# DLRM tower: alternating six and seven one-hot lookups by chunk parity, with a reworked start-up order and pad clearing moved to GpSimd

A Trainium2 kernel in raw Bass, reviewed for correctness before it was run.

## The reference

~~~python
import numpy as np
import jax
import jax.numpy as jnp
def _softmax(x, axis=-1):
    return jax.nn.softmax(x, axis=axis)
def _gelu(x):
    return jax.nn.gelu(x, approximate=True)
def _silu(x):
    return jax.nn.silu(x)
def _sigmoid(x):
    return jax.nn.sigmoid(x)
def _layernorm(x, axis=-1, eps=1e-05):
    m = jnp.mean(x, axis=axis, keepdims=True)
    v = jnp.var(x, axis=axis, keepdims=True)
    return (x - m) / jnp.sqrt(v + eps)
def _scatter_add(tgt, idx, src, axis=0):
    return tgt.at[idx].add(src)
def _segment_sum(src, seg, n):
    return jax.ops.segment_sum(src, seg, n)
kernel_name = 'mk_dlrm_tower_d1_rec_r8_2b71e3'
def setup_inputs(seed: int=0):
    np.random.seed(seed)
    _w = jnp.asarray
    def _rec_inputs():
        import jax
        import jax.numpy as jnp
        _tk = jax.random.key(seed)
        ids = jnp.stack([jax.random.randint(jax.random.fold_in(_tk, 200 + f), (2048,), 0, v, jnp.int32) for f, v in enumerate([1000, 1000, 125000, 1250, 1000, 12500, 12500, 12500, 1000, 1000, 1000, 12500, 1000, 1250, 12500, 12500, 1000, 1250, 12500, 1000, 12500, 1000, 12500, 1250, 1000, 1000])], axis=1)
        tbl_0 = 0.05 * jax.random.normal(jax.random.fold_in(_tk, 500 + 0), (1000, 128), jnp.float32)
        tbl_1 = 0.05 * jax.random.normal(jax.random.fold_in(_tk, 500 + 1), (1000, 128), jnp.float32)
        tbl_2 = 0.05 * jax.random.normal(jax.random.fold_in(_tk, 500 + 2), (125000, 128), jnp.float32)
        tbl_3 = 0.05 * jax.random.normal(jax.random.fold_in(_tk, 500 + 3), (1250, 128), jnp.float32)
        tbl_4 = 0.05 * jax.random.normal(jax.random.fold_in(_tk, 500 + 4), (1000, 128), jnp.float32)
        tbl_5 = 0.05 * jax.random.normal(jax.random.fold_in(_tk, 500 + 5), (12500, 128), jnp.float32)
        tbl_6 = 0.05 * jax.random.normal(jax.random.fold_in(_tk, 500 + 6), (12500, 128), jnp.float32)
        tbl_7 = 0.05 * jax.random.normal(jax.random.fold_in(_tk, 500 + 7), (12500, 128), jnp.float32)
        tbl_8 = 0.05 * jax.random.normal(jax.random.fold_in(_tk, 500 + 8), (1000, 128), jnp.float32)
        tbl_9 = 0.05 * jax.random.normal(jax.random.fold_in(_tk, 500 + 9), (1000, 128), jnp.float32)
        tbl_10 = 0.05 * jax.random.normal(jax.random.fold_in(_tk, 500 + 10), (1000, 128), jnp.float32)
        tbl_11 = 0.05 * jax.random.normal(jax.random.fold_in(_tk, 500 + 11), (12500, 128), jnp.float32)
        tbl_12 = 0.05 * jax.random.normal(jax.random.fold_in(_tk, 500 + 12), (1000, 128), jnp.float32)
        tbl_13 = 0.05 * jax.random.normal(jax.random.fold_in(_tk, 500 + 13), (1250, 128), jnp.float32)
        tbl_14 = 0.05 * jax.random.normal(jax.random.fold_in(_tk, 500 + 14), (12500, 128), jnp.float32)
        tbl_15 = 0.05 * jax.random.normal(jax.random.fold_in(_tk, 500 + 15), (12500, 128), jnp.float32)
        tbl_16 = 0.05 * jax.random.normal(jax.random.fold_in(_tk, 500 + 16), (1000, 128), jnp.float32)
        tbl_17 = 0.05 * jax.random.normal(jax.random.fold_in(_tk, 500 + 17), (1250, 128), jnp.float32)
        tbl_18 = 0.05 * jax.random.normal(jax.random.fold_in(_tk, 500 + 18), (12500, 128), jnp.float32)
        tbl_19 = 0.05 * jax.random.normal(jax.random.fold_in(_tk, 500 + 19), (1000, 128), jnp.float32)
        tbl_20 = 0.05 * jax.random.normal(jax.random.fold_in(_tk, 500 + 20), (12500, 128), jnp.float32)
        tbl_21 = 0.05 * jax.random.normal(jax.random.fold_in(_tk, 500 + 21), (1000, 128), jnp.float32)
        tbl_22 = 0.05 * jax.random.normal(jax.random.fold_in(_tk, 500 + 22), (12500, 128), jnp.float32)
        tbl_23 = 0.05 * jax.random.normal(jax.random.fold_in(_tk, 500 + 23), (1250, 128), jnp.float32)
        tbl_24 = 0.05 * jax.random.normal(jax.random.fold_in(_tk, 500 + 24), (1000, 128), jnp.float32)
        tbl_25 = 0.05 * jax.random.normal(jax.random.fold_in(_tk, 500 + 25), (1000, 128), jnp.float32)
        _rk = jax.random.fold_in(_tk, 7)
        r_dense_features = -0.000520686 + 1.00062 * jax.random.normal(jax.random.fold_in(_rk, 101), (2048, 128), jnp.float32)
        W_top1 = 0.0405887 * jax.random.normal(jax.random.fold_in(_tk, 801), (607, 512), jnp.float32)
        W_top2 = 0.0441942 * jax.random.normal(jax.random.fold_in(_tk, 802), (512, 256), jnp.float32)
        W_top3 = 0.0625 * jax.random.normal(jax.random.fold_in(_tk, 803), (256, 1), jnp.float32)
        b_top1 = jnp.zeros((512,), jnp.float32)
        b_top2 = jnp.zeros((256,), jnp.float32)
        return (r_dense_features, ids, tbl_0, tbl_1, tbl_2, tbl_3, tbl_4, tbl_5, tbl_6, tbl_7, tbl_8, tbl_9, tbl_10, tbl_11, tbl_12, tbl_13, tbl_14, tbl_15, tbl_16, tbl_17, tbl_18, tbl_19, tbl_20, tbl_21, tbl_22, tbl_23, tbl_24, tbl_25, W_top1, b_top1, W_top2, b_top2, W_top3)
    r_dense_features, ids, tbl_0, tbl_1, tbl_2, tbl_3, tbl_4, tbl_5, tbl_6, tbl_7, tbl_8, tbl_9, tbl_10, tbl_11, tbl_12, tbl_13, tbl_14, tbl_15, tbl_16, tbl_17, tbl_18, tbl_19, tbl_20, tbl_21, tbl_22, tbl_23, tbl_24, tbl_25, W_top1, b_top1, W_top2, b_top2, W_top3 = _rec_inputs()
    def _L0_rec_setup():
        import jax, jax.numpy as jnp
        import numpy as np
        B, F, D = (2048, 26, 128)
        key = jax.random.key(seed)
        k1, k2 = jax.random.split(key)
        dense_features = jax.random.normal(k1, (B, D), dtype=jnp.float32)
        sparse_values = jax.random.normal(k2, (B, F, D), dtype=jnp.float32)
        return {'dense_features': dense_features, 'sparse_values': sparse_values}
    _L0_rec_all = _L0_rec_setup()
    _L0_rec_in = {k: v for k, v in _L0_rec_all.items() if k in ()}
    del _L0_rec_all
    return {'r_dense_features': r_dense_features, 'ids': ids, 'tbl_0': tbl_0, 'tbl_1': tbl_1, 'tbl_2': tbl_2, 'tbl_3': tbl_3, 'tbl_4': tbl_4, 'tbl_5': tbl_5, 'tbl_6': tbl_6, 'tbl_7': tbl_7, 'tbl_8': tbl_8, 'tbl_9': tbl_9, 'tbl_10': tbl_10, 'tbl_11': tbl_11, 'tbl_12': tbl_12, 'tbl_13': tbl_13, 'tbl_14': tbl_14, 'tbl_15': tbl_15, 'tbl_16': tbl_16, 'tbl_17': tbl_17, 'tbl_18': tbl_18, 'tbl_19': tbl_19, 'tbl_20': tbl_20, 'tbl_21': tbl_21, 'tbl_22': tbl_22, 'tbl_23': tbl_23, 'tbl_24': tbl_24, 'tbl_25': tbl_25, 'W_top1': W_top1, 'b_top1': b_top1, 'W_top2': W_top2, 'b_top2': b_top2, 'W_top3': W_top3}
def reference(r_dense_features, ids, tbl_0, tbl_1, tbl_2, tbl_3, tbl_4, tbl_5, tbl_6, tbl_7, tbl_8, tbl_9, tbl_10, tbl_11, tbl_12, tbl_13, tbl_14, tbl_15, tbl_16, tbl_17, tbl_18, tbl_19, tbl_20, tbl_21, tbl_22, tbl_23, tbl_24, tbl_25, W_top1, b_top1, W_top2, b_top2, W_top3):
    import jax
    import jax.numpy as jnp
    def _L0_rec_ref(dense_features, sparse_values):
        import jax, jax.numpy as jnp
        import numpy as np
        B, F, D = (2048, 26, 128)
        sd = jnp.einsum('bfd,bd->bf', sparse_values, dense_features)
        ss = jnp.einsum('bfd,bgd->bfg', sparse_values, sparse_values)
        iu, ju = jnp.triu_indices(F, k=1)
        pairs = ss[:, iu, ju]
        return jnp.concatenate([dense_features, sd, pairs], axis=1)
    e = jnp.stack([tbl_0[ids[:, 0]], tbl_1[ids[:, 1]], tbl_2[ids[:, 2]], tbl_3[ids[:, 3]], tbl_4[ids[:, 4]], tbl_5[ids[:, 5]], tbl_6[ids[:, 6]], tbl_7[ids[:, 7]], tbl_8[ids[:, 8]], tbl_9[ids[:, 9]], tbl_10[ids[:, 10]], tbl_11[ids[:, 11]], tbl_12[ids[:, 12]], tbl_13[ids[:, 13]], tbl_14[ids[:, 14]], tbl_15[ids[:, 15]], tbl_16[ids[:, 16]], tbl_17[ids[:, 17]], tbl_18[ids[:, 18]], tbl_19[ids[:, 19]], tbl_20[ids[:, 20]], tbl_21[ids[:, 21]], tbl_22[ids[:, 22]], tbl_23[ids[:, 23]], tbl_24[ids[:, 24]], tbl_25[ids[:, 25]]], axis=1)
    z = _L0_rec_ref(r_dense_features, e)
    z = z.reshape(z.shape[0], -1)
    h = jnp.concatenate([z, r_dense_features], axis=1)
    h = jnp.maximum(h @ W_top1 + b_top1, 0.0)
    h = jnp.maximum(h @ W_top2 + b_top2, 0.0)
    y = h @ W_top3
    return y
_drawn_inputs = setup_inputs
def setup_inputs(seed=0):
    import zlib
    import numpy as np
    out = dict(_drawn_inputs(seed))
    spreads = {'b_top1': (0.0, 0.1), 'b_top2': (0.0, 0.1)}
    factors = {}
    for name, (base, spread) in spreads.items():
        noise = np.random.default_rng([zlib.crc32(name.encode()), seed]).standard_normal(out[name].shape)
        drawn = base * np.exp(spread * noise) if base else spread * noise
        out[name] = jnp.asarray(drawn.astype(out[name].dtype))
    for name, factor in factors.items():
        out[name] = (out[name] * factor).astype(out[name].dtype)
    return out
~~~

## The kernel before

This version passed the check below.

~~~python
import concourse.bass as bass
from concourse import mybir
from concourse.alu_op_type import AluOpType as ALU
from contextlib import ExitStack
B, F, D = 2048, 26, 128
ROWS = [1000, 1000, 125000, 1250, 1000, 12500, 12500, 12500, 1000, 1000, 1000, 12500, 1000,
        1250, 12500, 12500, 1000, 1250, 12500, 1000, 12500, 1000, 12500, 1250, 1000, 1000]
N1, N2 = 512, 256
P = 128
NF = F + 1
SMALL = min(ROWS)
ONEHOT = [f for f in range(F) if ROWS[f] == SMALL][:7]
GATHERED = [f for f in range(F) if f not in ONEHOT]
NO, NG = len(ONEHOT), len(GATHERED)
CH = 256
TILES = CH // P
NCH = B // CH
Q = 4
NI = NF - 1
QS = CH // Q
UNITS = -(-NG // 2)
UNIT = [GATHERED[2 * u:2 * u + 2] for u in range(UNITS)]
RPP = 8
TP = SMALL // RPP
FS = 32
GPU = 8
GUNITS = QS // GPU
NJ = NF - 1
PAIRS = NF * (NF - 1) // 2
ZC = -(-PAIRS // P)
IDS = [(0, 4), (4, NO)]
ROWS_IN_DOTS = {1: 0, 4: 1, 7: 2}
ROWS_IN_LOOKUPS = {u: u + 3 for u in range(NO)}
LAYER2_AT, LAYER3_AT = 4, 6
WEIGHT_DMAS = ZC + 6
DMA = 16
def pair_runs():
    row, runs = 0, []
    for i in range(NF - 1):
        j = i
        while j < NJ:
            block, p0 = divmod(row, P)
            m = min(NJ - j, P - p0)
            runs.append((i, j, m, block, p0))
            row += m
            j += m
    return runs
RUNS = pair_runs()
Z_DMAS = len(RUNS) + 1
def dlrm_tower(nc, dense_t, idx, pair_idx, ids_t, tables, w1, b1, w2, b2, w3, y):
    fp32, fp32r, i32 = mybir.dt.float32, mybir.dt.float32r, mybir.dt.int32
    ACT = mybir.ActivationFunctionType
    dots_dram = nc.dram_tensor("dots_scratch", (2, NI, NJ, CH), fp32, kind="Internal").ap()
    dots_last = nc.dram_tensor("dots_last_scratch", (NI * NJ, CH), fp32, kind="Internal").ap()
    ctx = ExitStack()
    with ctx:
        def sb(name, shape, dt):
            return ctx.enter_context(nc.sbuf_tensor(name, shape, dt))
        def ps(name, shape, dt):
            return ctx.enter_context(nc.psum_tensor(name, shape, dt))
        def sem(name):
            return ctx.enter_context(nc.semaphore(name))
        feat = sb("feat", [P, 2, QS, Q, FS], fp32)
        table_hi = sb("table_hi", [P, NO, RPP * D], fp32r)
        table_lo = sb("table_lo", [P, NO, RPP * D], fp32r)
        onehot = sb("onehot", [P, 2, RPP, CH], fp32r)
        ids_bc = sb("ids_bc", [P, NO, CH], i32)
        rows = sb("rows", [P, UNITS, 2, TILES, D], fp32)
        dense_sb = sb("dense_sb", [P, 2, CH], fp32)
        pair_idx_sb = sb("pair_idx_sb", [P, ZC], i32)
        idx_sb = sb("idx_sb", [P, 2, NG * TILES], i32)
        dots = sb("dots", [P, 2, NJ * QS], fp32)
        zt = sb("zt", [P, ZC + 1, CH], fp32)
        w1_sb = sb("w1_sb", [P, ZC + 1, N1], fp32)
        w2_sb = sb("w2_sb", [P, N1 // P, N2], fp32)
        w3_sb = sb("w3_sb", [P, N2 // P], fp32)
        b1_sb = sb("b1_sb", [P, N1 // P], fp32)
        b2_sb = sb("b2_sb", [P, N2 // P], fp32)
        h1 = sb("h1", [P, N1 // P, CH], fp32)
        h2 = sb("h2", [P, N2 // P, CH], fp32)
        y_sb = sb("y_sb", [P, B // P], fp32)
        row_i = sb("row_i", [P, 1], i32)
        row_f = sb("row_f", [P, 1], fp32)
        ident = sb("ident", [P, P], fp32)
        ids_local = ids_bc[:].bitcast(fp32)
        diag = h1[:, 2, 0:P].bitcast(i32)
        w1_dense2 = h1[:, 0:2, :].rearrange("p a b -> p (a b)")
        feat1 = feat[:, 1].rearrange("p g q f -> p (g q f)")
        def raw_table(u):
            if u == 0:
                return dots[:, 0, 0:RPP * D]
            return feat1[:, (u - 1) * RPP * D:u * RPP * D]
        tr_ps = ps("tr_ps", [P, 2, CH], fp32)
        oh_ps = ps("oh_ps", [P, 512], fp32)
        dot_ps = ps("dot_ps", [P, 2, 2, 512], fp32)
        mlp_ps = ps("mlp_ps", [P, 2, 512], fp32)
        idx_loaded = [sem(f"idx_loaded{p}") for p in range(2)]
        ids_loaded = [sem(f"ids_loaded{j}") for j in range(len(IDS))]
        rows_loaded = [sem(f"rows_loaded{u}") for u in range(UNITS)]
        dense_loaded = [sem(f"dense_loaded{p}") for p in range(2)]
        table_loaded = [sem(f"table_loaded{u}") for u in range(NO)]
        pair_idx_loaded = sem("pair_idx_loaded")
        pairs_gathered = sem("pairs_gathered")
        last_stored = sem("last_stored")
        dense_out = sem("dense_out")
        weights_loaded = sem("weights_loaded")
        slot_free = sem("slot_free")
        pads_zeroed = sem("pads_zeroed")
        pads0_zeroed = sem("pads0_zeroed")
        iotas_made = sem("iotas_made")
        ids_shifted = sem("ids_shifted")
        row_f_made = sem("row_f_made")
        ident_made = sem("ident_made")
        hi_made = sem("hi_made")
        lo_made = sem("lo_made")
        w1_summed = sem("w1_summed")
        onehot_made = sem("onehot_made")
        transposed = sem("transposed")
        transposed_out = sem("transposed_out")
        looked_up = sem("looked_up")
        looked_up_out = sem("looked_up_out")
        dots_done = sem("dots_done")
        dots_out_act = sem("dots_out_act")
        dots_out_dve = sem("dots_out_dve")
        dots_stored = sem("dots_stored")
        z_loaded = sem("z_loaded")
        l1_done = sem("l1_done")
        h1_made = sem("h1_made")
        l2_done = sem("l2_done")
        h2_made = sem("h2_made")
        l3_done = sem("l3_done")
        y_made = sem("y_made")
        y_stored = sem("y_stored")
        def chunk(h, par):
            return 2 * h + par
        def feat_view(par, f0, nf, step):
            v = feat[:, par].rearrange("p g q f -> p f q g")
            return v[:, f0:f0 + step * (nf - 1) + 1:step]
        def dot_copy(par, v, q):
            p = slice(32 * q, 32 * q + NI)
            dst = dots[p, par, :].rearrange("p (j g) -> p g j", j=NJ)[:, v * GPU:(v + 1) * GPU, :]
            src = dot_ps[p, v % 2, :, 0:GPU // 2 * Q * NJ].rearrange("p k (g q j) -> p k g q j", q=Q, j=NJ)
            return dst.rearrange("p (k g) j -> p k g j", k=2), src[:, :, :, q, :]
        block = ctx.enter_context(nc.Block())
        @block.sync
        def _(sp):
            def load_idx(h, par):
                sp.dma_start(idx_sb[:, par, :], idx[bass.ds(chunk(h, par), 1)].rearrange("a p x -> (a p) x")
                             ).then_inc(idx_loaded[par], DMA)
            def load_ids(h, par, j):
                a, b = IDS[j]
                src = ids_t[bass.ds(chunk(h, par), 1), a:b, :].rearrange("a f b -> a (f b)")
                sp.dma_start(ids_bc[:, a:b, :].rearrange("p f b -> p (f b)"),
                             src.broadcast_to([P, (b - a) * CH])).then_inc(ids_loaded[j], DMA)
            def load_dense(h, par):
                sp.dma_start(dense_sb[:, par, :], dense_t[bass.ds(chunk(h, par), 1)].rearrange("a p b -> (a p) b")
                             ).then_inc(dense_loaded[par], DMA)
            def load_table(u):
                raw = raw_table(u)
                src = tables[ONEHOT[u]].rearrange("(r c) d -> r (c d)", c=RPP)
                sp.dma_start(raw[0:120], src[0:120]).then_inc(table_loaded[u], DMA)
                sp.dma_start(raw[120:TP], src[120:TP]).then_inc(table_loaded[u], DMA)
            def next_dense(h, par):
                n = chunk(h, par)
                if not (isinstance(n, int) and n == 0):
                    sp.wait_ge(dense_out, n)
                load_dense(*((h, 1) if par == 0 else (h + 1, 0)))
            def next_ids(h, par):
                for j in range(len(IDS)):
                    sp.wait_ge(onehot_made, (chunk(h, par) + 1) * NO + IDS[j][1])
                    load_ids(h + 1, par, j)
            def next_idx(h, par):
                sp.wait_ge(transposed, (chunk(h, par) + 1) * UNITS)
                load_idx(h + 1, par)
            def make_z(h, par, last=False):
                n = chunk(h, par)
                sp.wait_ge(dots_out_act, GUNITS * (n + 1))
                sp.wait_ge(dots_out_dve, GUNITS * (n + 1))
                dst = dots_last.rearrange("(i j) b -> i j b", j=NJ) if last else dots_dram[par]
                stored = last_stored if last else dots_stored
                for q in range(Q):
                    sp.dma_start(dst[:, :, q * QS:(q + 1) * QS],
                                 dots[32 * q:32 * q + NI, par, :].rearrange("p (j g) -> p j g", j=NJ)
                                 ).then_inc(stored, DMA)
                if not (isinstance(n, int) and n == 0):
                    sp.wait_ge(l1_done, N1 // P * n)
                sp.dma_start(zt[:, ZC, :], dense_t[bass.ds(n, 1)].rearrange("a p b -> (a p) b")
                             ).then_inc(z_loaded, DMA)
                if last:
                    return
                sp.wait_ge(dots_stored, Q * DMA * (n + 1))
                for i, j, m, block, p0 in RUNS:
                    sp.dma_start(zt[p0:p0 + m, block, :], dots_dram[par, i, j:j + m, :]).then_inc(z_loaded, DMA)
            load_idx(0, 0)
            load_table(0)
            load_ids(0, 0, 0)
            sp.wait_ge(pads_zeroed, 1)
            for u in range(1, 4):
                load_table(u)
            load_ids(0, 0, 1)
            for u in range(4, NO):
                load_table(u)
            load_dense(0, 0)
            load_idx(0, 1)
            for j in range(len(IDS)):
                sp.wait_ge(onehot_made, IDS[j][1])
                load_ids(0, 1, j)
            for c in range(ZC):
                m = min(P, PAIRS - c * P)
                sp.dma_start(w1_sb[0:m, c, :], w1[D + c * P:D + c * P + m, :]).then_inc(weights_loaded, DMA)
            sp.dma_start(w1_sb[:, ZC, :], w1[0:D, :]).then_inc(weights_loaded, DMA)
            sp.wait_ge(ident_made, 1)
            sp.dma_start(w1_dense2, w1[D + PAIRS:, :]).then_inc(weights_loaded, DMA)
            sp.dma_start(w2_sb[:], w2.rearrange("(c p) n -> p c n", p=P)).then_inc(weights_loaded, DMA)
            sp.dma_start(w3_sb[:], w3).then_inc(weights_loaded, DMA)
            sp.dma_start(b1_sb[:], b1).then_inc(weights_loaded, DMA)
            sp.dma_start(b2_sb[:], b2).then_inc(weights_loaded, DMA)
            sp.dma_start(pair_idx_sb[:], pair_idx).then_inc(pair_idx_loaded, DMA)
            next_dense(0, 0)
            next_ids(0, 0)
            next_idx(0, 0)
            next_dense(0, 1)
            make_z(0, 0)
            next_ids(0, 1)
            next_idx(0, 1)
            with sp.Fori(1, NCH // 2 - 1) as h:
                next_dense(h, 0)
                make_z(h - 1, 1)
                next_ids(h, 0)
                next_idx(h, 0)
                next_dense(h, 1)
                make_z(h, 0)
                next_ids(h, 1)
                next_idx(h, 1)
            last = NCH // 2 - 1
            next_dense(last, 0)
            make_z(last - 1, 1)
            make_z(last, 0)
            make_z(last, 1, last=True)
            sp.wait_ge(y_made, NCH)
            sp.dma_start(y, y_sb[:]).then_inc(y_stored, DMA)
            sp.wait_ge(y_stored, DMA)
        @block.gpsimd
        def _(pool):
            nc.gpsimd.iota(row_i[:], [[1, 1]], base=0, channel_multiplier=RPP)
            nc.gpsimd.iota(diag, [[1, P]], base=0, channel_multiplier=-1).then_inc(iotas_made, 1)
            def gathers(h, par):
                pool.wait_ge(idx_loaded[par], DMA * (h + 1))
                pool.sem_inc(slot_free, 1)
                for u in range(UNITS):
                    if not (isinstance(h, int) and h == 0 and par == 0):
                        pool.wait_ge(transposed, (chunk(h, par) - 1) * UNITS + u + 1)
                        pool.sem_inc(slot_free, 1)
                    for k in range(len(UNIT[u])):
                        g = 2 * u + k
                        for t in range(TILES):
                            nc.gpsimd.indirect_dma_start(
                                rows[:, u, k, t, :], None, tables[GATHERED[g]],
                                bass.IndirectOffsetOnAxis(
                                    ap=idx_sb[:, par, g * TILES + t:g * TILES + t + 1], axis=0),
                            ).then_inc(rows_loaded[u], DMA)
            gathers(0, 0)
            gathers(0, 1)
            with pool.Fori(1, NCH // 2) as h:
                gathers(h, 0)
                gathers(h, 1)
            pool.wait_ge(pair_idx_loaded, DMA)
            pool.wait_ge(l1_done, N1 // P * (NCH - 1))
            pool.wait_ge(last_stored, Q * DMA)
            for c in range(ZC):
                m = min(P, PAIRS - c * P)
                nc.gpsimd.indirect_dma_start(
                    zt[0:m, c, :], None, dots_last,
                    bass.IndirectOffsetOnAxis(ap=pair_idx_sb[0:m, c:c + 1], axis=0)).then_inc(pairs_gathered, DMA)
        @block.scalar
        def _(act):
            def split_hi(u):
                act.wait_ge(table_loaded[u], 2 * DMA)
                nc.scalar.activation(table_hi[0:TP, u, :], raw_table(u)[0:TP], ACT.Copy).then_inc(hi_made, 1)
            def dense_to_feat(h, par):
                act.wait_ge(dense_loaded[par], DMA * (h + 1))
                nc.scalar.activation(feat_view(par, 0, 1, 1)[:, 0],
                                     dense_sb[:, par, :].rearrange("p (q g) -> p q g", q=Q),
                                     ACT.Copy).then_inc(dense_out, 1)
            def transposed_to_feat(h, par, u):
                act.wait_ge(transposed, chunk(h, par) * UNITS + u + 1)
                m, step = len(UNIT[u]), UNIT[u][-1] - UNIT[u][0]
                nc.scalar.activation(feat_view(par, UNIT[u][0] + 1, m, max(step, 1)),
                                     tr_ps[:, 0:m].rearrange("p f (q g) -> p f q g", q=Q),
                                     ACT.Copy).then_inc(transposed_out, 1)
            def looked_up_to_feat(h, par, u):
                act.wait_ge(looked_up, chunk(h, par) * NO + u + 1)
                nc.scalar.activation(feat_view(par, ONEHOT[u] + 1, 1, 1)[:, 0],
                                     oh_ps[:, 0:CH].rearrange("p (q g) -> p q g", q=Q),
                                     ACT.Copy).then_inc(looked_up_out, 1)
            def dots_to_sbuf(h, par, v):
                act.wait_ge(dots_done, chunk(h, par) * GUNITS + v + 1)
                for q in range(Q // 2):
                    last = nc.scalar.activation(*dot_copy(par, v, q), ACT.Copy)
                last.then_inc(dots_out_act, 1)
            def relu1(h, par, x):
                act.wait_ge(l1_done, chunk(h, par) * (N1 // P) + x + 1)
                nc.scalar.activation(h1[:, x, :], mlp_ps[:, x % 2, 0:CH], ACT.Relu,
                                     bias=b1_sb[:, x:x + 1]).then_inc(h1_made, 1)
            def relu2(h, par, x):
                act.wait_ge(l2_done, chunk(h, par) * (N2 // P) + x + 1)
                nc.scalar.activation(h2[:, x, :], mlp_ps[:, x, 0:CH], ACT.Relu,
                                     bias=b2_sb[:, x:x + 1]).then_inc(h2_made, 1)
            def output(h, par):
                n = chunk(h, par)
                act.wait_ge(l3_done, n + 1)
                nc.scalar.activation(y_sb[:, bass.ds(n * TILES, TILES)], mlp_ps[:, 0, 0:TILES],
                                     ACT.Copy).then_inc(y_made, 1)
            def mlp_step(h, par, u):
                if u < N1 // P:
                    relu1(h, par, u)
                if u == LAYER2_AT:
                    for x in range(N2 // P):
                        relu2(h, par, x)
                if u == LAYER3_AT:
                    output(h, par)
            def slot(h, par, dot=None, look=None, mlp=None):
                dense_to_feat(h, par)
                for v in range(GUNITS):
                    if dot:
                        dots_to_sbuf(*dot, v)
                    if v in ROWS_IN_DOTS:
                        transposed_to_feat(h, par, ROWS_IN_DOTS[v])
                for u in range(NO):
                    if look:
                        looked_up_to_feat(*look, u)
                    if mlp:
                        mlp_step(*mlp, u)
                    if u in ROWS_IN_LOOKUPS:
                        transposed_to_feat(h, par, ROWS_IN_LOOKUPS[u])
            split_hi(0)
            split_hi(1)
            for u in range(NO):
                if u + 2 < NO:
                    split_hi(u + 2)
                looked_up_to_feat(0, 0, u)
            slot(0, 0, look=(0, 1))
            slot(0, 1, dot=(0, 0), look=(1, 0))
            act.wait_ge(weights_loaded, WEIGHT_DMAS * DMA)
            act.wait_ge(w1_summed, 1)
            with act.Fori(1, NCH // 2 - 1) as h:
                slot(h, 0, dot=(h - 1, 1), look=(h, 1), mlp=(h - 1, 0))
                slot(h, 1, dot=(h, 0), look=(h + 1, 0), mlp=(h - 1, 1))
            last = NCH // 2 - 1
            slot(last, 0, dot=(last - 1, 1), look=(last, 1), mlp=(last - 1, 0))
            dense_to_feat(last, 1)
            for v in range(GUNITS):
                dots_to_sbuf(last, 0, v)
                if v in ROWS_IN_DOTS:
                    transposed_to_feat(last, 1, ROWS_IN_DOTS[v])
            for u in range(NO):
                mlp_step(last - 1, 1, u)
                if u in ROWS_IN_LOOKUPS:
                    transposed_to_feat(last, 1, ROWS_IN_LOOKUPS[u])
            for v in range(GUNITS):
                dots_to_sbuf(last, 1, v)
            for u in range(NO):
                mlp_step(last, 0, u)
            for u in range(NO):
                mlp_step(last, 1, u)
        @block.vector
        def _(dve):
            nc.vector.memset(feat[:, 1, :, :, NF:FS], 0.0).then_inc(pads_zeroed, 1)
            dve.wait_ge(iotas_made, 1)
            nc.vector.tensor_copy(row_f[:], row_i[:]).then_inc(row_f_made, 1)
            nc.vector.tensor_scalar(ident[:], diag, 0.0, None, ALU.is_equal).then_inc(ident_made, 1)
            dve.wait_ge(row_f_made, 1)
            def split_lo(u):
                dve.wait_ge(hi_made, u + 1)
                nc.vector.tensor_tensor(table_lo[0:TP, u, :], raw_table(u)[0:TP],
                                        table_hi[0:TP, u, :].bitcast(fp32), ALU.subtract).then_inc(lo_made, 1)
            def shift_ids(h, par, j):
                a, b = IDS[j]
                dve.wait_ge(ids_loaded[j], DMA * (chunk(h, par) + 1))
                nc.vector.tensor_scalar(ids_local[:, a:b, :], ids_bc[:, a:b, :], row_f[:, 0:1], None,
                                        ALU.subtract).then_inc(ids_shifted, 1)
                dve.wait_ge(ids_shifted, chunk(h, par) * len(IDS) + j + 1)
            def make_onehot(h, par, u, c0=0, c1=RPP):
                n = chunk(h, par)
                if c0 == 0 and u in [a for a, b in IDS]:
                    shift_ids(h, par, [a for a, b in IDS].index(u))
                if c0 == 0 and not (isinstance(n, int) and n == 0 and u < 2):
                    dve.wait_ge(looked_up, n * NO + u - 1)
                for c in range(c0, c1):
                    last = nc.vector.tensor_scalar(onehot[0:TP, (NO * par + u) % 2, c, :],
                                                   ids_local[0:TP, u, :], float(c), None, ALU.is_equal)
                if c1 == RPP:
                    last.then_inc(onehot_made, 1)
            def dots_to_sbuf(h, par, v):
                dve.wait_ge(dots_done, chunk(h, par) * GUNITS + v + 1)
                for q in range(Q // 2, Q):
                    last = nc.vector.tensor_copy(*dot_copy(par, v, q))
                last.then_inc(dots_out_dve, 1)
            def slot(dot=None, look=None):
                for v in range(GUNITS):
                    if dot:
                        dots_to_sbuf(*dot, v)
                    if look and v >= GUNITS - 4:
                        u, half = divmod(v - (GUNITS - 4), 2)
                        make_onehot(*look, u, half * RPP // 2, (half + 1) * RPP // 2)
                if look:
                    for u in range(2, NO):
                        make_onehot(*look, u)
            for u in range(NO):
                split_lo(u)
                make_onehot(0, 0, u)
                if u == 1:
                    nc.vector.memset(feat[:, 0, :, :, NF:FS], 0.0).then_inc(pads0_zeroed, 1)
            slot(look=(0, 1))
            dve.wait_ge(weights_loaded, WEIGHT_DMAS * DMA)
            nc.vector.tensor_tensor(w1_sb[:, ZC, :], w1_sb[:, ZC, :], w1_dense2, ALU.add).then_inc(w1_summed, 1)
            slot(dot=(0, 0), look=(1, 0))
            with dve.Fori(1, NCH // 2 - 1) as h:
                slot(dot=(h - 1, 1), look=(h, 1))
                slot(dot=(h, 0), look=(h + 1, 0))
            last = NCH // 2 - 1
            slot(dot=(last - 1, 1), look=(last, 1))
            slot(dot=(last, 0))
            slot(dot=(last, 1))
        @block.tensor
        def _(pe):
            def is_first(h, par, u=0):
                return isinstance(h, int) and h == 0 and par == 0 and u == 0
            def transposes(h, par, u):
                pe.wait_ge(rows_loaded[u], DMA * len(UNIT[u]) * TILES * (chunk(h, par) + 1))
                if not is_first(h, par, u):
                    pe.wait_ge(transposed_out, chunk(h, par) * UNITS + u)
                for k in range(len(UNIT[u])):
                    for t in range(TILES):
                        last = nc.tensor.transpose(tr_ps[:, k, t * P:(t + 1) * P], rows[:, u, k, t, :], ident[:])
                last.then_inc(transposed, 1)
            def lookup(h, par, u):
                n = chunk(h, par)
                if isinstance(n, int) and n == 0:
                    pe.wait_ge(lo_made, u + 1)
                pe.wait_ge(onehot_made, n * NO + u + 1)
                if not is_first(h, par, u):
                    pe.wait_ge(looked_up_out, n * NO + u)
                for part in (table_lo, table_hi):
                    for c in range(RPP):
                        last = nc.tensor.matmul(oh_ps[:, 0:CH], part[0:TP, u, c * D:(c + 1) * D],
                                                onehot[0:TP, (NO * par + u) % 2, c, :],
                                                start=(part is table_lo and c == 0),
                                                stop=(part is table_hi and c == RPP - 1))
                last.then_inc(looked_up, 1)
            def dot_products(h, par, v):
                n = chunk(h, par)
                if v == 0:
                    pe.wait_ge(transposed_out, UNITS * (n + 1))
                    pe.wait_ge(looked_up_out, NO * (n + 1))
                    pe.wait_ge(dense_out, n + 1)
                if not (isinstance(n, int) and n == 0 and v < 2):
                    pe.wait_ge(dots_out_act, n * GUNITS + v - 1)
                    pe.wait_ge(dots_out_dve, n * GUNITS + v - 1)
                for k in range(2):
                    for gi in range(GPU // 2):
                        g = v * GPU + k * (GPU // 2) + gi
                        last = nc.tensor.matmul(dot_ps[0:FS * (Q - 1) + NI, v % 2, k, gi * Q * NJ:(gi + 1) * Q * NJ],
                                                feat[:, par, g].rearrange("p q f -> p (q f)")[:, 0:FS * (Q - 1) + NI],
                                                feat[:, par, g, :, 1:NF],
                                                start=True, stop=True)
                last.then_inc(dots_done, 1)
            def layer1(h, par, x, last_chunk=False):
                n = chunk(h, par)
                first = isinstance(n, int) and n == 0
                if x == 0:
                    pe.wait_ge(z_loaded, DMA * (Z_DMAS * n + (1 if last_chunk else Z_DMAS)))
                    if last_chunk:
                        pe.wait_ge(pairs_gathered, DMA * ZC)
                    if not first:
                        pe.wait_ge(y_made, n)
                if x == 1 and not first:
                    pe.wait_ge(h2_made, n * (N2 // P))
                if x >= 2:
                    pe.wait_ge(h1_made, n * (N1 // P) + x - 1)
                for c in range(ZC + 1):
                    m = PAIRS - c * P if c == ZC - 1 else P
                    last = nc.tensor.matmul(mlp_ps[:, x % 2, 0:CH], w1_sb[0:m, c, x * P:(x + 1) * P],
                                            zt[0:m, c, :], start=(c == 0), stop=(c == ZC))
                last.then_inc(l1_done, 1)
            def layer2(h, par):
                pe.wait_ge(h1_made, (N1 // P) * (chunk(h, par) + 1))
                for x in range(N2 // P):
                    for c in range(N1 // P):
                        last = nc.tensor.matmul(mlp_ps[:, x, 0:CH], w2_sb[:, c, x * P:(x + 1) * P],
                                                h1[:, c, :], start=(c == 0), stop=(c == N1 // P - 1))
                    last.then_inc(l2_done, 1)
            def layer3(h, par):
                pe.wait_ge(h2_made, (N2 // P) * (chunk(h, par) + 1))
                for t in range(TILES):
                    for c in range(N2 // P):
                        last = nc.tensor.matmul(mlp_ps[:, 0, t:t + 1], h2[:, c, t * P:(t + 1) * P],
                                                w3_sb[:, c:c + 1], start=(c == 0), stop=(c == N2 // P - 1))
                last.then_inc(l3_done, 1)
            def mlp_step(h, par, u, last_chunk=False):
                if u < N1 // P:
                    layer1(h, par, u, last_chunk)
                if u == LAYER2_AT:
                    layer2(h, par)
                if u == LAYER3_AT:
                    layer3(h, par)
            def slot(h, par, dot=None, look=None, mlp=None):
                for v in range(GUNITS):
                    if dot:
                        dot_products(*dot, v)
                    if v in ROWS_IN_DOTS:
                        transposes(h, par, ROWS_IN_DOTS[v])
                for u in range(NO):
                    if look:
                        lookup(*look, u)
                    if mlp:
                        mlp_step(*mlp, u)
                    if u in ROWS_IN_LOOKUPS:
                        transposes(h, par, ROWS_IN_LOOKUPS[u])
            for u in range(NO):
                lookup(0, 0, u)
            pe.wait_ge(ident_made, 1)
            slot(0, 0, look=(0, 1))
            pe.wait_ge(pads0_zeroed, 1)
            slot(0, 1, dot=(0, 0), look=(1, 0))
            pe.wait_ge(weights_loaded, WEIGHT_DMAS * DMA)
            pe.wait_ge(w1_summed, 1)
            with pe.Fori(1, NCH // 2 - 1) as h:
                slot(h, 0, dot=(h - 1, 1), look=(h, 1), mlp=(h - 1, 0))
                slot(h, 1, dot=(h, 0), look=(h + 1, 0), mlp=(h - 1, 1))
            last = NCH // 2 - 1
            slot(last, 0, dot=(last - 1, 1), look=(last, 1), mlp=(last - 1, 0))
            for v in range(GUNITS):
                dot_products(last, 0, v)
                if v in ROWS_IN_DOTS:
                    transposes(last, 1, ROWS_IN_DOTS[v])
            for u in range(NO):
                mlp_step(last - 1, 1, u)
                if u in ROWS_IN_LOOKUPS:
                    transposes(last, 1, ROWS_IN_LOOKUPS[u])
            for v in range(GUNITS):
                dot_products(last, 1, v)
            for u in range(NO):
                mlp_step(last, 0, u)
            for u in range(NO):
                mlp_step(last, 1, u, last_chunk=True)
def kernel(**inputs):
    import numpy as np
    import concourse.bacc as bacc
    from concourse.bass_utils import run_bass_kernel_spmd
    nc = bacc.Bacc("TRN2", target_bir_lowering=False, num_devices=1)
    ids = np.ascontiguousarray(inputs["ids"])
    dense = np.asarray(inputs["r_dense_features"])
    pair_idx = np.zeros((P, ZC), np.int32)
    for i, j, m, block, p0 in RUNS:
        pair_idx[p0:p0 + m, block] = i * NJ + j + np.arange(m)
    arrays = {
        "dense_t": dense.reshape(NCH, CH, D).transpose(0, 2, 1),
        "idx": ids[:, GATHERED].reshape(NCH, TILES, P, NG).transpose(0, 2, 3, 1).reshape(NCH, P, NG * TILES),
        "pair_idx": pair_idx,
        "ids_t": ids[:, ONEHOT].reshape(NCH, CH, NO).transpose(0, 2, 1),
    }
    for f in range(F):
        arrays[f"tbl_{f}"] = inputs[f"tbl_{f}"]
    arrays["W_top1"], arrays["W_top2"] = inputs["W_top1"], inputs["W_top2"]
    for name in ("b_top1", "b_top2", "W_top3"):
        arrays[name] = np.asarray(inputs[name]).reshape(-1, P).T
    arrays = {name: np.ascontiguousarray(a) for name, a in arrays.items()}
    aps = {name: nc.dram_tensor(name + "_dram", a.shape, mybir.dt.from_np(a.dtype), kind="ExternalInput").ap()
           for name, a in arrays.items()}
    y = nc.dram_tensor("y_dram", (P, B // P), mybir.dt.float32, kind="ExternalOutput").ap()
    dlrm_tower(nc, aps["dense_t"], aps["idx"], aps["pair_idx"], aps["ids_t"], [aps[f"tbl_{f}"] for f in range(F)],
               aps["W_top1"], aps["b_top1"], aps["W_top2"], aps["b_top2"], aps["W_top3"], y)
    r = run_bass_kernel_spmd(nc, [{name + "_dram": a for name, a in arrays.items()}], core_ids=[0])
    return r.results[0]["y_dram"].T.reshape(B, 1)
~~~

## The change

The kernel splits the embedding work between one-hot matmul lookups and indirect gathers. This version does six lookups on even chunks and seven on odd chunks, so feature 12 is gathered on even chunks and looked up on odd ones, and all lookup counts follow `before(h, par)`. At the start, chunk 0's row transposes are interleaved with the lookups of chunks 0 and 1 instead of all following chunk 0's lookups. The pad memsets move from VectorE to GpSimd, and the last raw table is staged in the idle half of `dots`.

~~~diff
--- before.py
+++ after.py
@@ -8,33 +8,40 @@
 N1, N2 = 512, 256
 P = 128
 NF = F + 1
 SMALL = min(ROWS)
-ONEHOT = [f for f in range(F) if ROWS[f] == SMALL][:7]
-GATHERED = [f for f in range(F) if f not in ONEHOT]
-NO, NG = len(ONEHOT), len(GATHERED)
+LOOKUPS = (6, 7)
+NO = max(LOOKUPS)
+ONEHOT = [f for f in range(F) if ROWS[f] == SMALL][:NO]
+GATHERED = [[f for f in range(F) if f not in ONEHOT[:k]] for k in LOOKUPS]
 CH = 256
 TILES = CH // P
 NCH = B // CH
 Q = 4
 NI = NF - 1
 QS = CH // Q
-UNITS = -(-NG // 2)
-UNIT = [GATHERED[2 * u:2 * u + 2] for u in range(UNITS)]
+UNIT = [[fs[u:u + 2] for u in range(0, len(fs), 2)] for fs in GATHERED]
+UNITS = len(UNIT[0])
+assert UNITS == len(UNIT[1])
 RPP = 8
 TP = SMALL // RPP
 FS = 32
 GPU = 8
 GUNITS = QS // GPU
 NJ = NF - 1
 PAIRS = NF * (NF - 1) // 2
 ZC = -(-PAIRS // P)
-IDS = [(0, 4), (4, NO)]
+IDS = [[(0, 4), (4, k)] for k in LOOKUPS]
 ROWS_IN_DOTS = {1: 0, 4: 1, 7: 2}
 ROWS_IN_LOOKUPS = {u: u + 3 for u in range(NO)}
+ROWS_AT_START = [{0: 0, 1: 1, 3: 2, 4: 3}, {0: 4, 1: 5, 3: 6, 5: 7}]
 LAYER2_AT, LAYER3_AT = 4, 6
 WEIGHT_DMAS = ZC + 6
 DMA = 16
+def before(h, par):
+    return sum(LOOKUPS) * h + sum(LOOKUPS[:par])
+def following(h, par):
+    return (h, 1) if par == 0 else (h + 1, 0)
 def pair_runs():
     row, runs = 0, []
     for i in range(NF - 1):
         j = i
@@ -67,9 +74,9 @@
         ids_bc = sb("ids_bc", [P, NO, CH], i32)
         rows = sb("rows", [P, UNITS, 2, TILES, D], fp32)
         dense_sb = sb("dense_sb", [P, 2, CH], fp32)
         pair_idx_sb = sb("pair_idx_sb", [P, ZC], i32)
-        idx_sb = sb("idx_sb", [P, 2, NG * TILES], i32)
+        idx_sb = sb("idx_sb", [P, 2, 2 * UNITS * TILES], i32)
         dots = sb("dots", [P, 2, NJ * QS], fp32)
         zt = sb("zt", [P, ZC + 1, CH], fp32)
         w1_sb = sb("w1_sb", [P, ZC + 1, N1], fp32)
         w2_sb = sb("w2_sb", [P, N1 // P, N2], fp32)
@@ -86,17 +93,17 @@
         diag = h1[:, 2, 0:P].bitcast(i32)
         w1_dense2 = h1[:, 0:2, :].rearrange("p a b -> p (a b)")
         feat1 = feat[:, 1].rearrange("p g q f -> p (g q f)")
         def raw_table(u):
-            if u == 0:
-                return dots[:, 0, 0:RPP * D]
+            if u in (0, NO - 1):
+                return dots[:, u // (NO - 1), 0:RPP * D]
             return feat1[:, (u - 1) * RPP * D:u * RPP * D]
         tr_ps = ps("tr_ps", [P, 2, CH], fp32)
         oh_ps = ps("oh_ps", [P, 512], fp32)
         dot_ps = ps("dot_ps", [P, 2, 2, 512], fp32)
         mlp_ps = ps("mlp_ps", [P, 2, 512], fp32)
         idx_loaded = [sem(f"idx_loaded{p}") for p in range(2)]
-        ids_loaded = [sem(f"ids_loaded{j}") for j in range(len(IDS))]
+        ids_loaded = [sem(f"ids_loaded{j}") for j in range(len(IDS[0]))]
         rows_loaded = [sem(f"rows_loaded{u}") for u in range(UNITS)]
         dense_loaded = [sem(f"dense_loaded{p}") for p in range(2)]
         table_loaded = [sem(f"table_loaded{u}") for u in range(NO)]
         pair_idx_loaded = sem("pair_idx_loaded")
@@ -104,9 +111,9 @@
         last_stored = sem("last_stored")
         dense_out = sem("dense_out")
         weights_loaded = sem("weights_loaded")
         slot_free = sem("slot_free")
-        pads_zeroed = sem("pads_zeroed")
+        pads1_zeroed = sem("pads1_zeroed")
         pads0_zeroed = sem("pads0_zeroed")
         iotas_made = sem("iotas_made")
         ids_shifted = sem("ids_shifted")
         row_f_made = sem("row_f_made")
@@ -147,9 +154,9 @@
             def load_idx(h, par):
                 sp.dma_start(idx_sb[:, par, :], idx[bass.ds(chunk(h, par), 1)].rearrange("a p x -> (a p) x")
                              ).then_inc(idx_loaded[par], DMA)
             def load_ids(h, par, j):
-                a, b = IDS[j]
+                a, b = IDS[par][j]
                 src = ids_t[bass.ds(chunk(h, par), 1), a:b, :].rearrange("a f b -> a (f b)")
                 sp.dma_start(ids_bc[:, a:b, :].rearrange("p f b -> p (f b)"),
                              src.broadcast_to([P, (b - a) * CH])).then_inc(ids_loaded[j], DMA)
             def load_dense(h, par):
@@ -163,12 +170,12 @@
             def next_dense(h, par):
                 n = chunk(h, par)
                 if not (isinstance(n, int) and n == 0):
                     sp.wait_ge(dense_out, n)
-                load_dense(*((h, 1) if par == 0 else (h + 1, 0)))
+                load_dense(*following(h, par))
             def next_ids(h, par):
-                for j in range(len(IDS)):
-                    sp.wait_ge(onehot_made, (chunk(h, par) + 1) * NO + IDS[j][1])
+                for j in range(len(IDS[0])):
+                    sp.wait_ge(onehot_made, before(*following(h, par)) + IDS[1 - par][j][1])
                     load_ids(h + 1, par, j)
             def next_idx(h, par):
                 sp.wait_ge(transposed, (chunk(h, par) + 1) * UNITS)
                 load_idx(h + 1, par)
@@ -193,18 +200,18 @@
                     sp.dma_start(zt[p0:p0 + m, block, :], dots_dram[par, i, j:j + m, :]).then_inc(z_loaded, DMA)
             load_idx(0, 0)
             load_table(0)
             load_ids(0, 0, 0)
-            sp.wait_ge(pads_zeroed, 1)
+            sp.wait_ge(pads1_zeroed, 1)
             for u in range(1, 4):
                 load_table(u)
             load_ids(0, 0, 1)
             for u in range(4, NO):
                 load_table(u)
             load_dense(0, 0)
             load_idx(0, 1)
-            for j in range(len(IDS)):
-                sp.wait_ge(onehot_made, IDS[j][1])
+            for j in range(len(IDS[0])):
+                sp.wait_ge(onehot_made, IDS[0][j][1])
                 load_ids(0, 1, j)
             for c in range(ZC):
                 m = min(P, PAIRS - c * P)
                 sp.dma_start(w1_sb[0:m, c, :], w1[D + c * P:D + c * P + m, :]).then_inc(weights_loaded, DMA)
@@ -243,23 +250,26 @@
         @block.gpsimd
         def _(pool):
             nc.gpsimd.iota(row_i[:], [[1, 1]], base=0, channel_multiplier=RPP)
             nc.gpsimd.iota(diag, [[1, P]], base=0, channel_multiplier=-1).then_inc(iotas_made, 1)
+            nc.gpsimd.memset(feat[:, 1, :, :, NF:FS], 0.0).then_inc(pads1_zeroed, 1)
             def gathers(h, par):
                 pool.wait_ge(idx_loaded[par], DMA * (h + 1))
                 pool.sem_inc(slot_free, 1)
                 for u in range(UNITS):
                     if not (isinstance(h, int) and h == 0 and par == 0):
                         pool.wait_ge(transposed, (chunk(h, par) - 1) * UNITS + u + 1)
                         pool.sem_inc(slot_free, 1)
-                    for k in range(len(UNIT[u])):
+                    for k in range(len(UNIT[par][u])):
                         g = 2 * u + k
                         for t in range(TILES):
                             nc.gpsimd.indirect_dma_start(
-                                rows[:, u, k, t, :], None, tables[GATHERED[g]],
+                                rows[:, u, k, t, :], None, tables[GATHERED[par][g]],
                                 bass.IndirectOffsetOnAxis(
                                     ap=idx_sb[:, par, g * TILES + t:g * TILES + t + 1], axis=0),
                             ).then_inc(rows_loaded[u], DMA)
+                    if isinstance(h, int) and h == 0 and par == 0 and u == 1:
+                        nc.gpsimd.memset(feat[:, 0, :, :, NF:FS], 0.0).then_inc(pads0_zeroed, 1)
             gathers(0, 0)
             gathers(0, 1)
             with pool.Fori(1, NCH // 2) as h:
                 gathers(h, 0)
@@ -283,14 +293,15 @@
                                      dense_sb[:, par, :].rearrange("p (q g) -> p q g", q=Q),
                                      ACT.Copy).then_inc(dense_out, 1)
             def transposed_to_feat(h, par, u):
                 act.wait_ge(transposed, chunk(h, par) * UNITS + u + 1)
-                m, step = len(UNIT[u]), UNIT[u][-1] - UNIT[u][0]
-                nc.scalar.activation(feat_view(par, UNIT[u][0] + 1, m, max(step, 1)),
+                fs = UNIT[par][u]
+                m, step = len(fs), fs[-1] - fs[0]
+                nc.scalar.activation(feat_view(par, fs[0] + 1, m, max(step, 1)),
                                      tr_ps[:, 0:m].rearrange("p f (q g) -> p f q g", q=Q),
                                      ACT.Copy).then_inc(transposed_out, 1)
             def looked_up_to_feat(h, par, u):
-                act.wait_ge(looked_up, chunk(h, par) * NO + u + 1)
+                act.wait_ge(looked_up, before(h, par) + u + 1)
                 nc.scalar.activation(feat_view(par, ONEHOT[u] + 1, 1, 1)[:, 0],
                                      oh_ps[:, 0:CH].rearrange("p (q g) -> p q g", q=Q),
                                      ACT.Copy).then_inc(looked_up_out, 1)
             def dots_to_sbuf(h, par, v):
@@ -326,21 +337,31 @@
                         dots_to_sbuf(*dot, v)
                     if v in ROWS_IN_DOTS:
                         transposed_to_feat(h, par, ROWS_IN_DOTS[v])
                 for u in range(NO):
-                    if look:
+                    if look and u < LOOKUPS[look[1]]:
                         looked_up_to_feat(*look, u)
                     if mlp:
                         mlp_step(*mlp, u)
                     if u in ROWS_IN_LOOKUPS:
                         transposed_to_feat(h, par, ROWS_IN_LOOKUPS[u])
             split_hi(0)
             split_hi(1)
-            for u in range(NO):
+            dense_to_feat(0, 0)
+            for u in range(LOOKUPS[0]):
                 if u + 2 < NO:
                     split_hi(u + 2)
                 looked_up_to_feat(0, 0, u)
-            slot(0, 0, look=(0, 1))
+                if u in ROWS_AT_START[0]:
+                    transposed_to_feat(0, 0, ROWS_AT_START[0][u])
+            for u in range(LOOKUPS[1]):
+                if LOOKUPS[0] + u + 2 < NO:
+                    split_hi(LOOKUPS[0] + u + 2)
+                looked_up_to_feat(0, 1, u)
+                if u in ROWS_AT_START[1]:
+                    transposed_to_feat(0, 0, ROWS_AT_START[1][u])
+            for u in range(max(ROWS_AT_START[1].values()) + 1, UNITS):
+                transposed_to_feat(0, 0, u)
             slot(0, 1, dot=(0, 0), look=(1, 0))
             act.wait_ge(weights_loaded, WEIGHT_DMAS * DMA)
             act.wait_ge(w1_summed, 1)
             with act.Fori(1, NCH // 2 - 1) as h:
@@ -364,9 +385,8 @@
             for u in range(NO):
                 mlp_step(last, 1, u)
         @block.vector
         def _(dve):
-            nc.vector.memset(feat[:, 1, :, :, NF:FS], 0.0).then_inc(pads_zeroed, 1)
             dve.wait_ge(iotas_made, 1)
             nc.vector.tensor_copy(row_f[:], row_i[:]).then_inc(row_f_made, 1)
             nc.vector.tensor_scalar(ident[:], diag, 0.0, None, ALU.is_equal).then_inc(ident_made, 1)
             dve.wait_ge(row_f_made, 1)
@@ -374,21 +394,21 @@
                 dve.wait_ge(hi_made, u + 1)
                 nc.vector.tensor_tensor(table_lo[0:TP, u, :], raw_table(u)[0:TP],
                                         table_hi[0:TP, u, :].bitcast(fp32), ALU.subtract).then_inc(lo_made, 1)
             def shift_ids(h, par, j):
-                a, b = IDS[j]
+                a, b = IDS[par][j]
                 dve.wait_ge(ids_loaded[j], DMA * (chunk(h, par) + 1))
                 nc.vector.tensor_scalar(ids_local[:, a:b, :], ids_bc[:, a:b, :], row_f[:, 0:1], None,
                                         ALU.subtract).then_inc(ids_shifted, 1)
-                dve.wait_ge(ids_shifted, chunk(h, par) * len(IDS) + j + 1)
+                dve.wait_ge(ids_shifted, chunk(h, par) * len(IDS[0]) + j + 1)
             def make_onehot(h, par, u, c0=0, c1=RPP):
-                n = chunk(h, par)
-                if c0 == 0 and u in [a for a, b in IDS]:
-                    shift_ids(h, par, [a for a, b in IDS].index(u))
-                if c0 == 0 and not (isinstance(n, int) and n == 0 and u < 2):
-                    dve.wait_ge(looked_up, n * NO + u - 1)
+                if c0 == 0 and u in [a for a, b in IDS[par]]:
+                    shift_ids(h, par, [a for a, b in IDS[par]].index(u))
+                if c0 == 0 and not (isinstance(h, int) and h == 0 and par == 0 and u < 2):
+                    back = 2 if u >= 2 else u + 1 + (LOOKUPS[1 - par] - 1 - u) % 2
+                    dve.wait_ge(looked_up, before(h, par) + u - back + 1)
                 for c in range(c0, c1):
-                    last = nc.vector.tensor_scalar(onehot[0:TP, (NO * par + u) % 2, c, :],
+                    last = nc.vector.tensor_scalar(onehot[0:TP, u % 2, c, :],
                                                    ids_local[0:TP, u, :], float(c), None, ALU.is_equal)
                 if c1 == RPP:
                     last.then_inc(onehot_made, 1)
             def dots_to_sbuf(h, par, v):
@@ -403,16 +423,17 @@
                     if look and v >= GUNITS - 4:
                         u, half = divmod(v - (GUNITS - 4), 2)
                         make_onehot(*look, u, half * RPP // 2, (half + 1) * RPP // 2)
                 if look:
-                    for u in range(2, NO):
+                    for u in range(2, LOOKUPS[look[1]]):
                         make_onehot(*look, u)
-            for u in range(NO):
+            for u in range(LOOKUPS[0]):
                 split_lo(u)
                 make_onehot(0, 0, u)
-                if u == 1:
-                    nc.vector.memset(feat[:, 0, :, :, NF:FS], 0.0).then_inc(pads0_zeroed, 1)
-            slot(look=(0, 1))
+            for u in range(LOOKUPS[1]):
+                if LOOKUPS[0] + u < NO:
+                    split_lo(LOOKUPS[0] + u)
+                make_onehot(0, 1, u)
             dve.wait_ge(weights_loaded, WEIGHT_DMAS * DMA)
             nc.vector.tensor_tensor(w1_sb[:, ZC, :], w1_sb[:, ZC, :], w1_dense2, ALU.add).then_inc(w1_summed, 1)
             slot(dot=(0, 0), look=(1, 0))
             with dve.Fori(1, NCH // 2 - 1) as h:
@@ -426,34 +447,35 @@
         def _(pe):
             def is_first(h, par, u=0):
                 return isinstance(h, int) and h == 0 and par == 0 and u == 0
             def transposes(h, par, u):
-                pe.wait_ge(rows_loaded[u], DMA * len(UNIT[u]) * TILES * (chunk(h, par) + 1))
+                loads = [DMA * TILES * len(UNIT[p][u]) for p in range(2)]
+                pe.wait_ge(rows_loaded[u], sum(loads) * h + sum(loads[:par + 1]))
                 if not is_first(h, par, u):
                     pe.wait_ge(transposed_out, chunk(h, par) * UNITS + u)
-                for k in range(len(UNIT[u])):
+                for k in range(len(UNIT[par][u])):
                     for t in range(TILES):
                         last = nc.tensor.transpose(tr_ps[:, k, t * P:(t + 1) * P], rows[:, u, k, t, :], ident[:])
                 last.then_inc(transposed, 1)
             def lookup(h, par, u):
-                n = chunk(h, par)
-                if isinstance(n, int) and n == 0:
+                m = before(h, par) + u
+                if isinstance(h, int) and h == 0:
                     pe.wait_ge(lo_made, u + 1)
-                pe.wait_ge(onehot_made, n * NO + u + 1)
+                pe.wait_ge(onehot_made, m + 1)
                 if not is_first(h, par, u):
-                    pe.wait_ge(looked_up_out, n * NO + u)
+                    pe.wait_ge(looked_up_out, m)
                 for part in (table_lo, table_hi):
                     for c in range(RPP):
                         last = nc.tensor.matmul(oh_ps[:, 0:CH], part[0:TP, u, c * D:(c + 1) * D],
-                                                onehot[0:TP, (NO * par + u) % 2, c, :],
+                                                onehot[0:TP, u % 2, c, :],
                                                 start=(part is table_lo and c == 0),
                                                 stop=(part is table_hi and c == RPP - 1))
                 last.then_inc(looked_up, 1)
             def dot_products(h, par, v):
                 n = chunk(h, par)
                 if v == 0:
                     pe.wait_ge(transposed_out, UNITS * (n + 1))
-                    pe.wait_ge(looked_up_out, NO * (n + 1))
+                    pe.wait_ge(looked_up_out, before(h, par) + LOOKUPS[par])
                     pe.wait_ge(dense_out, n + 1)
                 if not (isinstance(n, int) and n == 0 and v < 2):
                     pe.wait_ge(dots_out_act, n * GUNITS + v - 1)
                     pe.wait_ge(dots_out_dve, n * GUNITS + v - 1)
@@ -510,18 +532,23 @@
                         dot_products(*dot, v)
                     if v in ROWS_IN_DOTS:
                         transposes(h, par, ROWS_IN_DOTS[v])
                 for u in range(NO):
-                    if look:
+                    if look and u < LOOKUPS[look[1]]:
                         lookup(*look, u)
                     if mlp:
                         mlp_step(*mlp, u)
                     if u in ROWS_IN_LOOKUPS:
                         transposes(h, par, ROWS_IN_LOOKUPS[u])
-            for u in range(NO):
-                lookup(0, 0, u)
-            pe.wait_ge(ident_made, 1)
-            slot(0, 0, look=(0, 1))
+            for par in range(2):
+                for u in range(LOOKUPS[par]):
+                    lookup(0, par, u)
+                    if par == 0 and u == 0:
+                        pe.wait_ge(ident_made, 1)
+                    if u in ROWS_AT_START[par]:
+                        transposes(0, 0, ROWS_AT_START[par][u])
+            for u in range(max(ROWS_AT_START[1].values()) + 1, UNITS):
+                transposes(0, 0, u)
             pe.wait_ge(pads0_zeroed, 1)
             slot(0, 1, dot=(0, 0), look=(1, 0))
             pe.wait_ge(weights_loaded, WEIGHT_DMAS * DMA)
             pe.wait_ge(w1_summed, 1)
@@ -550,14 +577,18 @@
     from concourse.bass_utils import run_bass_kernel_spmd
     nc = bacc.Bacc("TRN2", target_bir_lowering=False, num_devices=1)
     ids = np.ascontiguousarray(inputs["ids"])
     dense = np.asarray(inputs["r_dense_features"])
+    idx = np.zeros((NCH, P, 2 * UNITS, TILES), ids.dtype)
+    for n in range(NCH):
+        fs = GATHERED[n % 2]
+        idx[n, :, :len(fs)] = ids[n * CH:(n + 1) * CH, fs].reshape(TILES, P, len(fs)).transpose(1, 2, 0)
     pair_idx = np.zeros((P, ZC), np.int32)
     for i, j, m, block, p0 in RUNS:
         pair_idx[p0:p0 + m, block] = i * NJ + j + np.arange(m)
     arrays = {
         "dense_t": dense.reshape(NCH, CH, D).transpose(0, 2, 1),
-        "idx": ids[:, GATHERED].reshape(NCH, TILES, P, NG).transpose(0, 2, 3, 1).reshape(NCH, P, NG * TILES),
+        "idx": idx.reshape(NCH, P, 2 * UNITS * TILES),
         "pair_idx": pair_idx,
         "ids_t": ids[:, ONEHOT].reshape(NCH, CH, NO).transpose(0, 2, 1),
     }
     for f in range(F):
~~~

## The check

The check is the build for the chip, then a run in the instruction-level simulator with its race detector on. The run must end, and the outputs must be finite and agree with the reference within bounds. The ways it can end:

A. it passes
B. a data race: two accesses to the same memory (SBUF, PSUM or DRAM) that nothing orders, a PSUM bank conflict among them
C. a semaphore race: a wait that different increments can meet, or an increment or clear that is not ordered with a wait and can change what the wait sees
D. deadlock or hang: instructions wait on each other for ever, whether the build finds the cycle, the simulator stops, or the run times out
E. NaN or inf turns up in an output or on the way
F. wrong values: finite, but they differ from the reference by more than the check allows
G. a read of memory that was never written or still holds another tile's data, or an access out of bounds
H. the build refuses the kernel: no space, an operand or instruction that the hardware rules do not allow, or a check of the builder such as low-precision accumulation
I. the chip stops the program with an error

## The review, before the run

**Feature split.** `ONEHOT` is [0,1,4,8,9,10,12]. Even chunks gather 20 features and odd chunks 19, so both have ten units and the assert holds. The last odd unit is `[25]`: one gather pair, one transpose pair, and `feat_view(1, 26, 1, 1)`. Every feature column is written once per chunk. The host `idx` layout is (P, feature, tile), matching `g * TILES + t`. Its zero padding is never used.

**One-hot slots (least trusted place).** The slot is now `u % 2`, and the distance to its previous user depends on parity.
- Odd chunk after six lookups: `u=0` has back = 1+5%2 = 2 (previous u=4, slot 0). `u=1` has back = 2+4%2 = 2 (previous u=5, slot 1).
- Even chunk after seven lookups: `u=0` has back = 1+6%2 = 1 (previous u=6, slot 0). `u=1` has back = 2+5%2 = 3 (previous u=5, slot 1).
- From `u=2` on, back is 2 within the same chunk.

Each `looked_up` wait therefore covers exactly the last reader. The back=1 wait needs all of (h,1)'s lookups, which PE runs in the preceding slot, so there is no cycle.

**Lookup counts.** `before` gives 0, 6, 13, 19, and so on up to 52 in total. PE, ACT and DVE all limit `u` to `LOOKUPS[look[1]]`. `dot_products(last, 1)` waits for 39+6+7 = 52 in `looked_up_out`.

**Gather counts.** Unit 9 adds 64 on even chunks and 32 on odd ones. `sum(loads) * h + sum(loads[:par + 1])` gives 96h+64 and 96h+96, which match. Refilling `rows` still waits on `transposed` of the previous chunk.

**Ids buffer.** `next_ids` waits for the following chunk's one-hots: 6+4 and 6+7, then 13+4 and 13+6. Column 6 is loaded and shifted only on odd chunks, so nothing unwritten is read. Each `ids_loaded[j]` still gets 16 per chunk.

**Start-up deadlock.**
- PE runs lookup 0, the ident wait and transpose 0, then goes on through `ROWS_AT_START`. ACT drains in the same order, and units 8 and 9 follow on both.
- `dense_to_feat(0, 0)` sits ahead of `split_hi(2)`, but SP issues `load_dense(0, 0)` after waiting only on `pads1_zeroed`.
- `split_hi(6)` comes at ACT's `u=4`, ahead of DVE's `split_lo(6)`.
- SP's waits for 4 and 6 one-hots depend only on work already issued.

**Staging reuse.** Tables 1 to 5 lie in `feat1`. ACT first overwrites it in `looked_up_to_feat(0, 1, 0)`. By then PE has passed `lo_made` ≥ 6, so the DVE reads are ordered through `looked_up`. ACT's own reads are ordered through the same chain, since DVE waits on `hi_made` before each `split_lo`. Table 6 is in `dots[:, 1, 0:1024]`, inside 1664 columns. The first copies into that half belong to chunk (0,1), after PE's `lo_made` ≥ 7 wait, and DVE has passed `hi_made` ≥ 7.

**Pads.** The `feat[:, 1]` memset signals `pads1_zeroed` before SP loads tables over it. PE is ordered behind it through the table loads. The `feat[:, 0]` memset touches columns 27 to 31, while ACT concurrently writes columns 0 to 26. PE waits on `pads0_zeroed` before the first dots. The Trainium skill's GPSIMD page warns that consecutive Pool instructions are no barrier between cores. Here no Pool instruction reads what the memsets write.

**PSUM.** The eight banks are split as before. Early transposes use `tr_ps` and lookups use `oh_ps`. Each is guarded by its evacuation count (`transposed_out`, `looked_up_out`), which meets the bank rule of the Trainium skill's PSUM page.

**Build.** SBUF grows by 16 bytes to about 201 KiB per partition, under the 208 KiB limit. No stale use of `NG`, `UNIT[u]`, `IDS[j]` or `pads_zeroed` remains. The register expressions keep the earlier linear form.

**Numerics.** Feature 12 by gather is an exact copy. The hi/lo lookup arithmetic is unchanged.

Chances: A 89%, B 4%, C 1%, D 2%, E 0.5%, F 1.5%, G 0.5%, H 1%, I 0.5%.

Forecast: A

## The result

The version passed the check.

## Which parts matter

Each of these was run through the same check:

- the change without its part at lines 378 to 443 (from `a, b = IDS[j]`) of the kernel before: was refused by the build ("IndexError: index 2 for dimension 1 is out of range [0, 2) for [128, 2, 256]. Note bass does not support negative indexing. /   line 601, in kernel: dlrm_tower(nc, aps["dense_t"], aps["idx"], aps["pair_idx"], aps["ids_t"], [aps[f"tbl_{f}"] for f in range(F)], /   line 445, in dlrm_tower: @block.tensor")

## Why

The version passed. The account below is read from the code. The one run with a part left out settles little beyond the shape of the new lists.

**One-hot slots.** DVE writes `onehot[0:TP, u % 2, c, :]` and PE reads the same slot in `lookup`. DVE waits on `looked_up` for `before(h, par) + u - back + 1`, with `back = 2 if u >= 2 else u + 1 + (LOOKUPS[1 - par] - 1 - u) % 2`.
- After six lookups (odd chunk), `u=0` and `u=1` both get back 2, which points to the previous `u=4` and `u=5`.
- After seven (even chunk), `u=0` gets back 1, which points to `u=6`. `u=1` gets back 3, which points to `u=5`.

Each is the last reader of that slot. A flat distance of 2 would make the `looked_up` wait at an even chunk's `u=0` name lookup `u=5` and miss `u=6`. By the code that alone would not be a race here: DVE reaches that one-hot after a wait on `dots_done` for dot products that PE issues after lookup `u=6`, and matmuls complete in program order (not run).

**Gather counts.** Unit 9 holds two features on even chunks and one on odd chunks, so `rows_loaded[9]` rises by 64 and then 32. `sum(loads) * h + sum(loads[:par + 1])` gives 64, 96, 160, 192. The old product with `len(UNIT[par][u])` and `chunk + 1` would ask 64 at chunk 1, already reached by chunk 0. At chunk 2 it would ask 192 when only 160 can arrive, so PE would wait for ever (not run).

**Lookup counts.** PE, ACT and DVE all bound `u` by `LOOKUPS[look[1]]` and count with `before`. The total is 52, which is what `dot_products` of the last chunk waits for: 45 + 7.

**Ids buffer.** `next_ids` waits for the one-hots of the following chunk before it loads the chunk after that. Column 6 is loaded, shifted and read only on odd chunks.

**Raw tables.** Tables 1 to 5 lie in `feat1`. ACT's first write there is `looked_up_to_feat(0, 1, 0)`. It waits for a PE lookup that follows `lo_made` reaching 6, so DVE's reads are over. Table 6 lies in `dots[:, 1]`, which is first overwritten by chunk 1's dot copies. Those follow a PE lookup that waited for `lo_made` of 7.

**Pads.** SP waits on `pads1_zeroed` before loading tables over `feat[:, 1]`, and PE's first read there comes after lookups that depend on those loads. For `feat[:, 0]`, Pool writes columns 27 to 31 while ACT writes 0 to 26. PE holds at `pe.wait_ge(pads0_zeroed, 1)` before the first dot products.

**Start order.** PE and ACT walk `ROWS_AT_START` in the same sequence, then units 8 and 9. `dense_to_feat(0, 0)` now precedes `split_hi(2)`, but SP reaches `load_dense(0, 0)` after only the wait on `pads1_zeroed`.

**The run with a part left out.** Lines 378 to 443 span the DVE helpers and loops, PE's `transposes`, and the head of `lookup`. With them restored, `for k in range(len(UNIT[u]))` sees `UNIT[0]`, now a list of ten units. So `k` reaches 2 in `tr_ps`, whose shape is [128, 2, 256]. That fits the printed error and its place in `@block.tensor`.

The old `u in [a for a, b in IDS]` would compare integers with tuples and never shift the ids. The refusal does not show this.

**Not settled.** Because the build stopped first, no run tests the slot distances, the gather counts, the ids waits or the pad waits one by one. No run shows whether the new start is faster.

## On a chip

The pass shows correctness in the simulator, not the time saved by the new start order; nothing shown measures it. The Trainium skill's GPSIMD page says consecutive Pool instructions do not order the Q7 cores against each other, but by the code no Pool instruction reads what the moved memsets write, and PE and SP wait on their semaphores. Nothing shown was run on a chip.

## The review in hindsight

The forecast was right. The first useful step was to work out `back` for both parities: "Even chunk after seven lookups: `u=0` has back = 1+6%2 = 1 (previous u=6, slot 0)". At that boundary a fixed distance of two no longer names the slot's last reader, although DVE's earlier `dots_done` wait also orders this refill behind lookup `u=6`.

The second was the sum for unit 9, "96h+64 and 96h+96", which rules out both an early pass and a hang on that semaphore's count. The start-up trace, with the staging of tables 1 to 6, closed the rest.

One small looseness: "Feature 12 by gather is an exact copy" covers only the gather. On even chunks the row also goes through a PE transpose and an ACT copy. Those are the same path the other gathered features already used in the version that passed before, so the conclusion stands.

The check for stale uses named `UNIT[u]` and `IDS[j]`. The run with a part left out shows why that matters: among the restored lines, the leftover loop over `len(UNIT[u])` in PE's `transposes` is where the build stopped.

## What to carry to other kernels

When a per-trip amount starts to vary with parity, recompute every semaphore target as a running sum, and check the first two or three trips with numbers on both producer and consumer. For a two-slot buffer, name the last reader of each slot across the boundary between trips of different length. When a list gains a level of nesting, look up each old use: in the run above the build stopped at a leftover loop over `len(UNIT[u])`. A build that stops there says nothing about the counts behind it.
